# A change to a kernel

A Trainium2 kernel in raw Bass. Each change is traced through the code before it is run; then its result is given, and at the end why.

## The inputs

From the reference program:

~~~python
kernel_name = 'mk_rec_standalone_d1_rec_r8_8636de'
_drawn_inputs = setup_inputs
def setup_inputs(seed: int=0):
    np.random.seed(seed)
    _w = jnp.asarray
    def _rec_inputs():
        import jax
        import jax.numpy as jnp
        _rk = jax.random.key(seed)
        r_bottom_output = -0.000185639 + 0.999941 * jax.random.normal(jax.random.fold_in(_rk, 1), (2048, 27, 128), jnp.float32)
        return r_bottom_output
    r_bottom_output = _rec_inputs()
    def _L0_rec_setup():
        import jax, jax.numpy as jnp
        import numpy as np
        BATCH, NUM_INPUTS, EMB = (4096, 27, 128)
        TOP_SIZES = [1024, 1024, 512, 256, 1]
        INPUT_DIMS = NUM_INPUTS * (NUM_INPUTS - 1) // 2 + EMB + 1
        _TRIL_R, _TRIL_C = np.tril_indices(NUM_INPUTS, k=-1)
        key = jax.random.key(seed)
        ks = jax.random.split(key, 12)
        inp = {'bottom_output': jax.random.normal(ks[0], (BATCH, NUM_INPUTS, EMB), jnp.float32)}
        dims = [INPUT_DIMS] + TOP_SIZES
        for i in range(5):
            fan_in, fan_out = (dims[i], dims[i + 1])
            W = jax.random.normal(ks[1 + 2 * i], (fan_out, fan_in), jnp.float32) * np.sqrt(2.0 / (fan_in + fan_out))
            b = jax.random.normal(ks[2 + 2 * i], (fan_out,), jnp.float32) * np.sqrt(1.0 / fan_out)
            if i == 0:
                W = W.at[:, -1].set(0.0)
            inp[f'W{i}'] = W
            inp[f'b{i}'] = b
        return inp
    _L0_rec_all = _L0_rec_setup()
    _L0_rec_in = {k: v for k, v in _L0_rec_all.items() if k in ('W0', 'b0', 'W1', 'b1', 'W2', 'b2', 'W3', 'b3', 'W4', 'b4')}
    del _L0_rec_all
    return {'r_bottom_output': r_bottom_output, 'L0_rec_W0': _L0_rec_in['W0'], 'L0_rec_b0': _L0_rec_in['b0'], 'L0_rec_W1': _L0_rec_in['W1'], 'L0_rec_b1': _L0_rec_in['b1'], 'L0_rec_W2': _L0_rec_in['W2'], 'L0_rec_b2': _L0_rec_in['b2'], 'L0_rec_W3': _L0_rec_in['W3'], 'L0_rec_b3': _L0_rec_in['b3'], 'L0_rec_W4': _L0_rec_in['W4'], 'L0_rec_b4': _L0_rec_in['b4']}
def setup_inputs(seed=0):
    import zlib
    import numpy as np
    out = dict(_drawn_inputs(seed))
    spreads = {}
    factors = {'L0_rec_b0': 8.0, 'L0_rec_b1': 8.0, 'L0_rec_b2': 4.431}
    for name, (base, spread) in spreads.items():
        noise = np.random.default_rng([zlib.crc32(name.encode()), seed]).standard_normal(out[name].shape)
        drawn = base * np.exp(spread * noise) if base else spread * noise
        out[name] = jnp.asarray(drawn.astype(out[name].dtype))
    for name, factor in factors.items():
        out[name] = (out[name] * factor).astype(out[name].dtype)
    return out
~~~

## The kernel

This version passes the check below. Parts that the changes do not touch are left out, as marked.

~~~python
import numpy as np
import concourse.bass as bass
from concourse import mybir
from contextlib import ExitStack
BATCH, INPUTS, EMB = 2048, 27, 128
SIZES = [1024, 1024, 512, 256]
P = 128
CHUNK = 512
CHUNKS = BATCH // CHUNK
SUB = 128
SUBS = CHUNK // SUB
GROUP = 4
QUAD = P // GROUP
SLICE_GROUPS = 8
HALF_GROUPS = SLICE_GROUPS // 2
SCOLS = SLICE_GROUPS * GROUP * INPUTS
EVEN = INPUTS + INPUTS % 2
GCOLS = GROUP * EVEN
BANK = 512
SLICES_SUB = SUB // (GROUP * SLICE_GROUPS)
SLICES = SUBS * SLICES_SUB
HALVES = 2 * SLICES
APART = (INPUTS - 1) // 2
PAIR_TILES = 3
M_TILE = INPUTS // PAIR_TILES
PAIRS_TILE = M_TILE * APART
KT0 = 1 + PAIR_TILES
ZERO_ROW = PAIRS_TILE
XSLOTS = 4
KT1, KT2, KT3 = SIZES[0] // P, SIZES[1] // P, SIZES[2] // P
MT0, MT1, MT2, MT3 = (s // P for s in SIZES)
TILES = MT0 + MT1 + MT2 + MT3
# ... lines 33 to 39 stand in the diff
    rows[0] = np.arange(EMB)
    for t in range(PAIR_TILES):
        for i in range(PAIRS_TILE):
            m, k = M_TILE * t + i // APART, 1 + i % APART
            flat = (INPUTS + 1) * m + k
            if m == INPUTS - 1:
                r, c = k - 1, k + APART
            else:
                r, c = flat // INPUTS, flat % INPUTS
            hi, lo = max(r, c), min(r, c)
            rows[1 + t, i] = EMB + hi * (hi - 1) // 2 + lo
    rows[KT0 - 1, ZERO_ROW] = EMB + INPUTS * (INPUTS - 1) // 2
    return rows
def rec_program(nc, x_t, x0_t, w0, w1, w2, w3, w4, biases, b4, out):
# ... lines 54 to 57 left out
    with ctx:
        def sb(name, shape, dt=f32):
            return ctx.enter_context(nc.sbuf_tensor(name, shape, dt))
        def sem(name):
            return ctx.enter_context(nc.semaphore(name))
        with nc.sbuf_tensor("w0raw", [P, KT0, SIZES[0]], f32) as w0raw, \
                nc.sbuf_tensor("w2raw", [P, KT2 * SIZES[2]], f32) as w2raw, \
                nc.sbuf_tensor("w3raw", [P, KT3 * SIZES[3]], f32) as w3raw:
            pass
        w0l, w2l = sb("w0l", [P, KT0, SIZES[0]], f32r), sb("w2l", [P, KT2 * SIZES[2]], f32r)
        w3l = sb("w3l", [P, KT3 * SIZES[3]], f32r)
        w0h, w2h = sb("w0h", [P, KT0, SIZES[0]], f32r), sb("w2h", [P, KT2 * SIZES[2]], f32r)
        w3h = sb("w3h", [P, KT3 * SIZES[3]], f32r)
        w1s = sb("w1s", [P, 2, 2, KT1 * P], f32r)
        w1_parts = nc.dram_tensor("w1_parts", [MT1, P, 2, KT1 * P], f32, kind="Internal").ap()
        w4raw = sb("w4raw", [P, MT3, 1])
        w4s = sb("w4s", [P, MT3, 2], f32r)
        stage = sb("stage", [P, 2, LOAD])
        bias = sb("bias", [P, MT0 + MT1 + MT2 + MT3])
        bias4 = sb("bias4", [P, 1])
        ident = sb("ident", [P, P])
        xraw = sb("xraw", [P, XSLOTS, SCOLS])
        with nc.sbuf_tensor("xpad", [P, 2 * XSLOTS, SLICE_GROUPS * GROUP, QUAD], f32) as xpad:
            pass
        xs = sb("xs", [P, XSLOTS, 2, SLICE_GROUPS * GROUP, QUAD], f32r)
        x0raw = sb("x0raw", [P, CHUNK])
        grams2 = sb("grams2", [P, 2, SLICE_GROUPS, 2, INPUTS])
        grams = sb("grams", [P, SUB // GROUP, INPUTS])
        turned = sb("turned", [P, INPUTS, QUAD])
        sums = sb("sums", [P, INPUTS * INPUTS + APART])
        pairs = sb("pairs", [P, PAIR_TILES * PAIRS_TILE])
        featH, featL = sb("featH", [P, KT0, CHUNK], f32r), sb("featL", [P, KT0, CHUNK], f32r)
        h1h, h1l = sb("h1h", [P, MT0, CHUNK], f32r), sb("h1l", [P, MT0, CHUNK], f32r)
        h2h, h2l = sb("h2h", [P, 2, CHUNK], f32r), sb("h2l", [P, 2, CHUNK], f32r)
        act_out = sb("act_out", [P, 2, CHUNK])
        ysum = sb("ysum", [P, SUBS])
        y = sb("y", [P, CHUNKS * SUBS])
        H3 = MT0 - MT2
        work = ctx.enter_context(nc.psum_tensor("work", [P, 2, BANK], f32))
# ... lines 97 to 110 stand in the diff
        xpad_done = sem("xpad_done")
        xh_done, xl_done = sem("xh_done"), sem("xl_done")
        gram_done, grams_out, half_sums = sem("gram_done"), sem("grams_out"), sem("half_sums")
        turned_done, sums_done, pairs_done = sem("turned_done"), sem("sums_done"), sem("pairs_done")
        pairs_t, pairs_hi, pairs_lo = sem("pairs_t"), sem("pairs_hi"), sem("pairs_lo")
        dense_hi, dense_done = sem("dense_hi"), sem("dense_done")
        left_done, left_relu = sem("left_done"), sem("left_relu")
        left_hi, left_split = sem("left_hi"), sem("left_split")
        tile_done, relu_done = sem("tile_done"), sem("relu_done")
        hi_done, split_done = sem("hi_done"), sem("split_done")
        logits_done, ysum_done, y_done, out_done = sem("logits_done"), sem("ysum_done"), sem("y_done"), sem("out_done")
        def ge(eng, s, value):
            if not (isinstance(value, int) and value <= 0):
                eng.wait_ge(s, value)
        def at_first(c):
# ... lines 126 to 136 stand in the diff
            return 16 * (m // 2 + 1)
        def refilled(c, m):
            return 16 * (MT1 // 2 * (c - 1) + m // 2 + 1)
        EARLY = 2
        def nth(c, layer, m, more=True):
            if layer == 0 and m < EARLY:
                return m if at_first(c) else TILES * c + (m - EARLY if m == 0 else m)
            first = {0: 0, 1: MT0, 2: MT0 + MT1, 3: MT0 + MT1 + MT2 + (1 if more else 0)}
            return TILES * c + first[layer] + m
        def slot(layer, m, more=True):
            return nth(0, layer, m, more) % 2 if (layer, m) != (0, 1) else 1
# ... lines 148 to 172 stand in the diff
        LEFT_AFTER = SLICES - LEFT_AT
        def columns(c):
            return RIGHT if at_first(c) else slice(0, CHUNK)
        AHEAD = XSLOTS - 1
        def loads_at(m):
            return range(2 * m + 2 * XSLOTS + 2, min(2 * m + 2 * XSLOTS + 4, SLICES))
        def pair_bank(first):
            return acc[:, 2, :] if first else gps[:, 0, :]
        def first_banks(p):
            return acc[:, 0:2, :] if p % 2 else gps[:, :, :]
# ... lines 183 to 189 stand in the diff
                for step in range(step, step + steps):
                    if step in half_at:
                        on_half(half_at[step])
                    if step in turn_at:
                        on_turn(turn_at[step])
                step += 1
            for m in range(EARLY, MT0):
                passed(KT0)
                on_tile(0, m)
            for m in range(MT1):
                passed(KT1)
                on_tile(1, m)
                if m:
                    passed(MT2)
                after_tile(m)
            passed(MT2)
        @block.sync
        def _(sp):
            def load_x(g, p):
                n = SLICES * g + p
                if isinstance(g, int) and n < SLICES + XSLOTS:
                    ge(sp, xpad_done, n - XSLOTS + 1)
                elif p < XSLOTS:
                    sp.wait_ge(gram_done, 2 * (n - XSLOTS + 1))
                else:
                    sp.wait_ge(xl_done, parts(g, p - XSLOTS))
                sp.dma_start(xraw[:, p % XSLOTS, :], x_t[n, :, :]).then_inc(x_in[p % XSLOTS], 16)
            def load_x0(g):
                ge(sp, dense_done, g)
# ... lines 219 to 257 stand in the diff
                for m in range(MT1):
                    if c == 0:
                        keep_w1(m)
                        if m + 2 < MT1:
                            load_w1(m + 2)
                    elif m + 2 < MT1:
                        refill_w1(c, m + 2)
                    for p in loads_at(m) if more else []:
                        load_x(c + 1, p)
                    if later and m == 0:
                        load_x0(c + 2)
                if later:
                    for p in range(XSLOTS):
                        load_x(c + 2, p)
            for c in range(CHUNKS):
                body(c)
            sp.wait_ge(y_done, CHUNKS)
            sp.dma_start(out, y[:, :]).then_inc(out_done, 16)
            sp.wait_ge(out_done, 16)
        @block.gpsimd
        def _(pool):
            pool.memset(ident[:, :], 0.0).then_inc(ident_zero, 1)
# ... lines 280 to 305 stand in the diff
                n = HALVES * g + h
                act.wait_ge(gram_done, n + 1)
                if h % 2 == 0 and h >= 4:
                    act.wait_ge(half_sums, SLICES * (g - 1) + h // 2 - 1)
                at = h % 2 * HALF_GROUPS
                for q in range(GROUP):
                    rows = slice(q * QUAD, (q + 1) * QUAD)
                    src = gps[rows].rearrange("p b (g w) -> p (b g) w", w=2 * P)[:, :, 0:2 * GCOLS]
                    src = src.rearrange("p g (t c) -> p g t c", c=GCOLS)
                    last = act.activation(grams2[rows, h // 2 % 2, at:at + HALF_GROUPS, :, :],
                                          src[:, :, :, q * EVEN:q * EVEN + INPUTS], ACT.Copy)
                last.then_inc(grams_out, 1)
            def first_from_psum(p):
                act.wait_ge(gram_done, 2 * (p + 1))
                s = p // SLICES_SUB
                if p % SLICES_SUB == 0:
                    ge(act, turned_done, s - 1)
                at = p % SLICES_SUB * SLICE_GROUPS
                for q in range(GROUP):
                    rows = slice(q * QUAD, (q + 1) * QUAD)
                    src = first_banks(p)[rows, :, 0:HALF_GROUPS * GROUP * INPUTS]
                    src = src.rearrange("p b (g c) -> p b g c", c=GROUP * INPUTS)
                    dst = first_grams(s)[rows, at:at + SLICE_GROUPS, :].rearrange("p (b g) n -> p b g n", b=2)
                    last = act.activation(dst, src[:, :, :, q * INPUTS:(q + 1) * INPUTS], ACT.Copy)
                last.then_inc(grams_out, 2)
            def pairs_hi_part(g, s, first=False):
                act.wait_ge(pairs_t, SUBS * g + s + 1)
                dst = featH[0:PAIRS_TILE, 1:KT0, s * SUB:(s + 1) * SUB]
                src = pair_bank(first)[0:PAIRS_TILE, 0:PAIR_TILES * SUB].rearrange("p (t b) -> p t b", b=SUB)
                act.activation(dst, src, ACT.Copy).then_inc(pairs_hi, 1)
            def relu(c, layer, m, bank, more=True):
                n, row = nth(c, layer, m, more), [0, MT0, MT0 + MT1, MT0 + MT1 + MT2][layer] + m
                act.wait_ge(tile_done, n + 1)
                ge(act, split_done, n - 1)
                cols = columns(c) if layer == 0 else slice(0, CHUNK)
                act.activation(act_out[:, slot(layer, m, more), cols], bank[:, cols], ACT.Relu,
                               bias=bias[:, row:row + 1]).then_inc(relu_done, 1)
            def relu_left(m):
                act.wait_ge(left_done, m + 1)
                ge(act, left_split, m - 1)
                act.activation(act_out[:, m % 2, LEFT], work[:, m % 2, LEFT], ACT.Relu, bias=bias[:, m:m + 1])\
                   .then_inc(left_relu, 1)
# ... lines 348 to 384 stand in the diff
                        grams_from_psum(c + 1, h)
                def on_turn(s):
                    if more:
# ... lines 388 to 399 stand in the diff
                    relu(c + 1, 0, 0, work[:, 0, :])
                for m in range(MT3):
                    relu(c, 3, m, acc[:, m, :], more)
                if more:
# ... lines 404 to 409 stand in the diff
        def _(dve):
            for i in range(XSLOTS):
                dve.memset(xpad[:, 2 * i:2 * i + 2, :, INPUTS:], 0.0).then_inc(xpads_zero, 1)
            def input_parts(g, p):
                n = SLICES * g + p
                hi, lo = xs[:, p % XSLOTS, 0, :, 0:INPUTS], xs[:, p % XSLOTS, 1, :, 0:INPUTS]
                dve.wait_ge(x_in[p % XSLOTS], 16 * (SLICES // XSLOTS * g + p // XSLOTS + 1))
                ge(dve, gram_done, 2 * (n - XSLOTS + 1))
                dve.tensor_copy(hi, by_sample(xraw, p)).then_inc(xh_done, 1)
                dve.wait_ge(xh_done, parts(g, p))
                dve.tensor_tensor(lo, by_sample(xraw, p), hi.bitcast(f32), ALU.subtract).then_inc(xl_done, 1)
            def dense_parts(g):
# ... lines 422 to 424 left out
                dve.tensor_tensor(featL[:, 0, :], x0raw[:, :], featH[:, 0, :].bitcast(f32), ALU.subtract)\
                   .then_inc(dense_done, 1)
            def half_sum(g, p):
                n = SLICES * g + p
                dve.wait_ge(grams_out, 2 * (n + 1))
                ge(dve, turned_done, SUBS * g + p // SLICES_SUB)
                at = p % SLICES_SUB * SLICE_GROUPS
# ... lines 432 to 434 left out
            def choose_pairs(n):
# ... lines 436 to 438 left out
                once = bass.AP(v.tensor, v.offset, [v.ap[0], (INPUTS + 1, INPUTS), (1, APART)])
                dve.tensor_copy(pairs[:, :].rearrange("p (m k) -> p m k", k=APART), once).then_inc(pairs_done, 1)
            def first_pairs(s):
                dve.wait_ge(grams_out, 2 * SLICES_SUB * (s + 1))
# ... lines 443 to 446 left out
                dve.tensor_copy(sums[:, 0:INPUTS * INPUTS].rearrange("p (i j) -> p i j", j=INPUTS),
                                turned[:, :, 0:INPUTS]).then_inc(sums_done, 1)
                v = turned[:, 0, 0:APART]
                above = bass.AP(v.tensor, v.offset + APART + 1, [v.ap[0], (QUAD + 1, APART)])
                dve.tensor_copy(sums[:, INPUTS * INPUTS:], above).then_inc(sums_done, 1)
                choose_pairs(s)
            def pair_products(g, s):
                n = SUBS * g + s
                dve.wait_ge(half_sums, SLICES_SUB * (n + 1 - SUBS))
# ... lines 456 to 465 left out
                dve.tensor_tensor(sums[:, INPUTS * INPUTS:], above, below, ALU.add).then_inc(sums_done, 1)
                choose_pairs(n)
            def half_point(g, h):
                p = h // 2
                if h % 2 == 0:
                    if p + AHEAD < SLICES:
                        input_parts(g, p + AHEAD)
                else:
                    half_sum(g, p)
                    if p % SLICES_SUB == SLICES_SUB - 1:
                        pair_products(g, p // SLICES_SUB)
            def pairs_lo_part(g, s, first=False):
                dve.wait_ge(pairs_hi, SUBS * g + s + 1)
                at = slice(s * SUB, (s + 1) * SUB)
                src = pair_bank(first)[0:PAIRS_TILE, 0:PAIR_TILES * SUB].rearrange("p (t b) -> p t b", b=SUB)
                dve.tensor_tensor(featL[0:PAIRS_TILE, 1:KT0, at], src, featH[0:PAIRS_TILE, 1:KT0, at].bitcast(f32),
                                  ALU.subtract).then_inc(pairs_lo, 1)
            def split(c, layer, m, hi, lo, more=True):
                n, cols = nth(c, layer, m, more), columns(c) if layer == 0 else slice(0, CHUNK)
                full, hi, lo = act_out[:, slot(layer, m, more), cols], hi[:, cols], lo[:, cols]
                dve.wait_ge(relu_done, n + 1)
                dve.tensor_copy(hi, full).then_inc(hi_done, 1)
                dve.wait_ge(hi_done, n + 1)
                dve.tensor_tensor(lo, full, hi.bitcast(f32), ALU.subtract).then_inc(split_done, 1)
            def answers(c):
                dve.wait_ge(logits_done, c + 1)
                dve.tensor_reduce(ysum[:, :], acc[:, 3, 0:2 * SUBS].rearrange("p (s t) -> p s t", t=2),
                                  mybir.AxisListType.X, ALU.add).then_inc(ysum_done, 1)
                dve.wait_ge(ysum_done, c + 1)
                dve.tensor_scalar(y[:, c * SUBS:(c + 1) * SUBS], ysum[:, :], bias4[:, 0:1], None, ALU.add)\
                   .then_inc(y_done, 1)
            def split_left(m):
                full, hi, lo = act_out[:, m % 2, LEFT], h1h[:, m, LEFT], h1l[:, m, LEFT]
                dve.wait_ge(left_relu, m + 1)
# ... lines 500 to 505 stand in the diff
                dve.tensor_copy(xpad[:, p % (2 * XSLOTS), :, 0:INPUTS], by_sample(xraw, p)).then_inc(xpad_done, 1)
            dve.memset(featH[:, KT0 - 1, :].bitcast(f32), 0.0).then_inc(zero_done, 1)
            dve.memset(featL[:, KT0 - 1, :].bitcast(f32), 0.0).then_inc(zero_done, 1)
            dve.wait_ge(zero_done, 2)
# ... lines 510 to 518 stand in the diff
                if p > LEFT_AT:
                    split_left(p - LEFT_AT - 1)
                if p + PAD_AHEAD < SLICES:
# ... lines 522 to 537 stand in the diff
                        half_point(c + 1, h)
                def on_turn(s):
                    if more:
                        pairs_lo_part(c + 1, s)
                def on_tile(layer, m):
                    if layer == 0:
# ... lines 544 to 555 stand in the diff
                    split(c + 1, 0, 0, h1h[:, 0, :], h1l[:, 0, :])
                later = c + 2 < CHUNKS
                if later:
                    input_parts(c + 2, 0)
                for m in range(MT3):
                    split(c, 3, m, h2h[:, m, :], h2l[:, m, :], more)
                if later:
                    input_parts(c + 2, 1)
                if more:
                    split(c + 1, 0, 1, h1h[:, 1, :], h1l[:, 1, :])
                if later:
                    input_parts(c + 2, 2)
                if not more:
                    answers(c)
            for m in range(EARLY):
                split(0, 0, m, h1h[:, m, :], h1l[:, m, :])
            for c in range(CHUNKS):
                body(c, c + 1 < CHUNKS)
        @block.tensor
        def _(pe):
# ... lines 576 to 579 left out
            def first_gram(p):
                pe.wait_ge(xpad_done, p + 1)
                ge(pe, grams_out, 2 * (p - 1))
                for k in range(SLICE_GROUPS):
                    four = xpad[:, p % (2 * XSLOTS), k * GROUP:(k + 1) * GROUP, :]
                    at = k % HALF_GROUPS * GROUP * INPUTS
                    last = pe.matmul(first_banks(p)[:, k // HALF_GROUPS, at:at + GROUP * INPUTS],
                                     four.rearrange("p b n -> p (b n)"), four[:, :, 0:INPUTS], start=True, stop=True)
                last.then_inc(gram_done, 2)
            def gram_half(g, h, turned_before):
                n, p = HALVES * g + h, h // 2
                pe.wait_ge(xl_done, parts(g, p))
                pe.wait_ge(grams_out, n)
                pe.wait_ge(pairs_lo, SUBS * g + turned_before)
                for j in range(HALF_GROUPS):
                    k = h % 2 * HALF_GROUPS + j
                    four = slice(k * GROUP, (k + 1) * GROUP)
                    last = pe.matmul(gps[:, j // 2, j % 2 * 2 * P:j % 2 * 2 * P + 2 * GCOLS],
                                     xs[:, p % XSLOTS, 0, four, :].rearrange("p b n -> p (b n)"),
                                     xs[:, p % XSLOTS, :, four, 0:EVEN], start=True, stop=True)
                last.then_inc(gram_done, 1)
            def transpose_pairs(g, s, halves_before, first=False):
                pe.wait_ge(pairs_done, SUBS * g + s + 1)
                if first:
                    ge(pe, pairs_lo, s)
                else:
                    pe.wait_ge(grams_out, HALVES * g + halves_before)
                for t in range(PAIR_TILES):
                    last = pe.transpose(pair_bank(first)[0:PAIRS_TILE, t * SUB:(t + 1) * SUB],
                                        pairs[:, t * PAIRS_TILE:(t + 1) * PAIRS_TILE], ident[:, :])
                last.then_inc(pairs_t, 1)
            def layer0_products(m, samples, after_step=lambda: None):
                cols = slice(m * P, (m + 1) * P)
                for k in range(KT0):
                    rows = slice(0, P if k == 0 else PAIRS_TILE if k < KT0 - 1 else ZERO_ROW + 1)
                    last = product(work[:, m % 2, samples], w0h[rows, k, cols], w0l[rows, k, cols],
# ... lines 616 to 618 left out
                return last
            def layer0_left(m):
                if m == 0:
                    pe.wait_ge(w0_done, W0_LOADS)
                    pe.wait_ge(dense_done, 1)
                    pe.wait_ge(pairs_lo, SUBS // 2)
                ge(pe, left_relu, m - 1)
                layer0_products(m, LEFT).then_inc(left_done, 1)
            def layer0(c, m, after_step=lambda: None):
                if m == 0:
                    pe.wait_ge(dense_done, c + 1)
                    pe.wait_ge(pairs_lo, SUBS * (c + 1))
                if at_first(c) and m < EARLY:
                    pe.wait_ge(left_relu, MT0 - 1 + m)
                if m >= EARLY:
                    pe.wait_ge(relu_done, nth(c, 0, m) - 1)
                layer0_products(m, columns(c), after_step).then_inc(tile_done, 1)
# ... lines 636 to 642 stand in the diff
                if m == 0 and at_first(c):
                    pe.wait_ge(left_split, k + 1)
                if m == 0:
                    pe.wait_ge(split_done, nth(c, 0, max(k, EARLY)) + (k >= EARLY))
                cols = slice(k * P, (k + 1) * P)
                last = product(work[:, m % 2, :], w1s[:, m % 2, 0, cols], w1s[:, m % 2, 1, cols],
                               h1h[:, k, :], h1l[:, k, :], k == 0, k == KT1 - 1)
                if k == KT1 - 1:
# ... lines 651 to 656 stand in the diff
                                   k == 0, k == KT2 - 1)
                    if k == KT2 - 1:
                        last.then_inc(tile_done, 1)
                    after_step()
            def layer3(c, m):
                for k in range(KT3):
                    if m == 0:
                        pe.wait_ge(split_done, nth(c, 2, k) + 1)
                    cols = slice(k * SIZES[3] + m * P, k * SIZES[3] + (m + 1) * P)
                    last = product(acc[:, m, :], w3h[:, cols], w3l[:, cols], h1h[:, H3 + k, :], h1l[:, H3 + k, :],
                                   k == 0, k == KT3 - 1)
                last.then_inc(tile_done, 1)
            def layer4(c, more):
                pe.wait_ge(w4_done, 1)
                pe.wait_ge(split_done, nth(c, 3, MT3 - 1, more) + 1)
                for s in range(SUBS):
                    for k in range(MT3):
                        at = slice(s * SUB, (s + 1) * SUB)
                        dst = acc[:, 3, 2 * s:2 * s + 2]
                        pe.matmul(dst, h2h[:, k, at], w4s[:, k, :], start=k == 0, stop=False)
# ... lines 677 to 682 stand in the diff
                    transpose_pairs(0, (p - TRANSPOSE_AT) // SLICES_SUB, 0, True)
                if p >= LEFT_AT:
                    layer0_left(p - LEFT_AT)
            for m in range(LEFT_AFTER, MT0 - 1):
                layer0_left(m)
            transpose_pairs(0, SUBS - 1, 0, True)
            layer0_left(MT0 - 1)
# ... lines 690 to 705 stand in the diff
                    if c and m == EARLY:
                        layer4(c - 1, True)
                for m in range(MT1):
                    for k in range(KT1):
# ... lines 710 to 722 stand in the diff
                    layer0(c + 1, 1)
                else:
                    layer4(c, False)
            for c in range(CHUNKS):
                body(c, c + 1 < CHUNKS)
def kernel(**inputs):
# ... lines 729 to 731 left out
    W = [np.ascontiguousarray(inputs[f"L0_rec_W{i}"]) for i in range(5)]
    b = [np.ascontiguousarray(inputs[f"L0_rec_b{i}"]) for i in range(5)]
    xs = x.reshape(GROUP, QUAD, CHUNKS * SUBS, INPUTS, EMB)
    x_t = xs.transpose(2, 1, 0, 3, 4).reshape(CHUNKS * SLICES, SLICE_GROUPS * GROUP * INPUTS, EMB).transpose(0, 2, 1)
    x0_t = x[:, 0, :].reshape(P, CHUNKS, SUBS, EMB).transpose(1, 3, 2, 0).reshape(CHUNKS, EMB, CHUNK)
# ... lines 737 to 739 left out
    w1 = W[1].reshape(MT1, P, KT1, P).transpose(0, 3, 2, 1).reshape(MT1, P, KT1 * P)
    w2 = W[2].T.reshape(KT2, P, SIZES[2]).transpose(1, 0, 2).reshape(P, W2_LOADS, LOAD).transpose(1, 0, 2)
    w3 = W[3].T.reshape(KT3, P, SIZES[3]).transpose(1, 0, 2).reshape(P, KT3 * SIZES[3])
    w4 = W[4].reshape(MT3, P, 1).transpose(1, 0, 2)
    biases = np.concatenate([v.reshape(-1, P) for v in b[:4]]).T
# ... lines 745 to 749 left out
    args = [given("x_t", x_t), given("x0_t", x0_t), given("w0_t", w0), given("w1_t", w1), given("w2_t", w2),
            given("w3_t", w3), given("w4_t", w4), given("biases", biases), given("b4", b[4].reshape(1, 1))]
# ... lines 752 to 755 left out
~~~

## The check

Each version is built for the chip and then run in the instruction-level simulator with its race detector on. The run must end, and the outputs must be finite and agree with the reference within bounds. A version can fail by a data race, a semaphore race, a deadlock, NaN or inf, wrong values, a read of memory that it has not written, or a refusal by the build. The simulator fills memory that was never written with NaN and refuses most reads of bytes that still belong to an earlier tile.

## Change 1, to the kernel above

~~~diff
--- before.py
+++ after.py
@@ -33,7 +33,6 @@
 LOAD = 1024
 W0_LOADS = KT0
 W2_LOADS = KT2 * SIZES[2] // LOAD
-REST = W2_LOADS + 1
 assert SIZES[0] == KT1 * P == KT3 * SIZES[3] == LOAD and MT1 % 2 == 0 and SLICES % XSLOTS == 0
 def pair_features():
     rows = np.full((KT0, P), -1)
@@ -97,14 +96,17 @@
         acc = ctx.enter_context(nc.psum_tensor("acc", [P, 4, BANK], f32))
         gps = ctx.enter_context(nc.psum_tensor("gps", [P, 2, BANK], f32))
         small_in = sem("small_in")
-        w0_in, w23_in = [sem(f"w0_in{n}") for n in range(W0_LOADS)], [sem(f"w23_in{n}") for n in range(REST)]
+        w0_in = [sem(f"w0_in{n}") for n in range(W0_LOADS)]
+        w2_in, w3_in = [sem(f"w2_in{n}") for n in range(W2_LOADS)], sem("w3_in")
         w_in = [sem(f"w_in{i}") for i in range(2)]
         x_in = [sem(f"x_in{i}") for i in range(XSLOTS)]
         x0_in = sem("x0_in")
         ident_zero, ident_done, zero_done = sem("ident_zero"), sem("ident_done"), sem("zero_done")
-        xpads_zero, pads_done = sem("xpads_zero"), sem("pads_done")
+        xpads_zero = sem("xpads_zero")
         w0_hi, w0_done = sem("w0_hi"), sem("w0_done")
-        w_hi, w_done = sem("w_hi"), sem("w_done")
+        w1_hi, w1_done = sem("w1_hi"), sem("w1_done")
+        w2_hi, w2_done = sem("w2_hi"), sem("w2_done")
+        w3_hi, w3_done = sem("w3_hi"), sem("w3_done")
         w1_kept = [sem(f"w1_kept{i}") for i in range(2)]
         w1_in = [sem(f"w1_in{i}") for i in range(2)]
         w4_hi, w4_done = sem("w4_hi"), sem("w4_done")
@@ -126,11 +128,8 @@
             return isinstance(c, int) and c == 0
         def by_sample(buf, p):
             return buf[:, p % XSLOTS, :].rearrange("p (b n) -> p b n", n=INPUTS)
-        def w23(n):
-            if n == W2_LOADS:
-                return w3raw[:, :], w3h[:, :], w3l[:, :]
-            cols = slice(n * LOAD, (n + 1) * LOAD)
-            return w2raw[:, cols], w2h[:, cols], w2l[:, cols]
+        def w2_part(buf, n):
+            return buf[:, n * LOAD:(n + 1) * LOAD]
         def parts(g, p):
             return SLICES * (g - 1) + p + 1
         def kept(m):
@@ -148,25 +147,30 @@
         L0_STEPS = KT0 * (MT0 - EARLY)
         L1_STEPS = KT1 * MT1
         STEPS = L0_STEPS + L1_STEPS + MT2 * KT2
-        APART_STEPS, TURN_STEPS = 3, 6
         TURN_BEHIND = 10
-        half_at, turn_at, step = {}, {}, 1
-        for h in range(HALVES):
-            half_at[step] = h
-            sub, behind = divmod(h - TURN_BEHIND, 2 * SLICES_SUB)
-            if behind == 0 and sub >= 0:
-                turn_at[step + APART_STEPS] = sub
-                step += TURN_STEPS
-            else:
-                step += APART_STEPS
-        turn_at[STEPS - 6] = SUBS - 1
-        assert sorted(turn_at.values()) == list(range(SUBS)) and max(half_at) + 10 <= STEPS - 6
-        def before(step):
+        def plan(starts, gap, last):
+            half_at, turn_at, step = {}, {}, None
+            for h in range(HALVES):
+                step = starts[h] if h < len(starts) else step + 3
+                sub, behind = divmod(h - 1 - TURN_BEHIND, 2 * SLICES_SUB)
+                if behind == 0 and sub >= 0:
+                    turn_at[step] = sub
+                    step += gap
+                half_at[step] = h
+            turn_at[last] = SUBS - 1
+            assert sorted(turn_at.values()) == list(range(SUBS)) and max(half_at) < last < STEPS
+            return half_at, turn_at
+        plans = [plan([6, 11, 16, 21, 26], 2, STEPS - 1)] + [plan([1], 3, STEPS - 6)] * (CHUNKS - 2) + [({}, {})]
+        def before(c, step):
+            half_at, turn_at = plans[c]
             return (sum(x < step for x in half_at), sum(x < step for x in turn_at))
         LEFT, RIGHT = slice(0, CHUNK // 2), slice(CHUNK // 2, CHUNK)
-        W0_AFTER = [1, 3, 5, 7]
-        W23_AFTER = [11, 12, 13, 14, 15]
-        HI_BEHIND = 2
+        SMALL_AFTER = 3
+        W0_AFTER = [4, 6, 7, 9]
+        W0_HI_AFTER = [3, 5, 7, 9]
+        W0_LO_AT = [5, 6, 9, 10]
+        W4_AT = 10
+        WARM = 13
         PAD_AHEAD = 2
         TRANSPOSE_AT = SLICES_SUB + 2
         LEFT_AT = 2 * SLICES_SUB + 4
@@ -183,7 +187,8 @@
         def first_grams(s):
             return grams2[:, :, :, :, :].rearrange("p a g t n -> p (a g t) n") if s % 2 else grams[:, :, :]
         block = ctx.enter_context(nc.Block())
-        def interleave(on_half, on_turn, on_tile, after_tile):
+        def interleave(c, on_half, on_turn, on_tile, after_tile):
+            half_at, turn_at = plans[c]
             step = 0
             def passed(steps):
                 nonlocal step
@@ -219,39 +224,40 @@
                 sp.dma_start(x0raw[:, :], x0_t[g, :, :]).then_inc(x0_in, 16)
             def load_w1(m):
                 if m >= 2:
-                    sp.wait_ge(w_done, REST + m - 1)
+                    sp.wait_ge(w1_done, m - 1)
                 sp.dma_start(stage[:, m % 2, :], w1[m, :, :]).then_inc(w_in[m % 2], 16)
             def keep_w1(m):
-                sp.wait_ge(w_done, REST + m + 1)
+                sp.wait_ge(w1_done, m + 1)
                 sp.dma_start(w1_parts[m, :, :, :], w1s[:, m % 2, :, :].bitcast(f32)).then_inc(w1_kept[m % 2], 16)
             def refill_w1(c, m):
                 sp.wait_ge(w1_kept[m % 2], kept(m))
                 sp.wait_ge(tile_done, nth(c, 1, m - 2) + 1 if m >= 2 else nth(c - 1, 1, MT1 - 2 + m) + 1)
                 sp.dma_start(w1s[:, m % 2, :, :].bitcast(f32), w1_parts[m, :, :, :]).then_inc(w1_in[m % 2], 16)
-            load_x(0, 0)
-            sp.dma_start(w4raw[:, :, :], w4).then_inc(small_in, 16)
-            sp.dma_start(bias[:, :], biases).then_inc(small_in, 16)
-            sp.dma_start(bias4[:, :], b4.to_broadcast([P, 1])).then_inc(small_in, 16)
-            for p in range(1, SLICES):
+            for p in range(SLICES):
                 load_x(0, p)
+                if p == SMALL_AFTER:
+                    sp.dma_start(bias[:, :], biases).then_inc(small_in, 16)
+                    sp.dma_start(w4raw[:, :, :], w4).then_inc(small_in, 16)
+                    sp.dma_start(bias4[:, :], b4.to_broadcast([P, 1])).then_inc(small_in, 16)
                 if p in W0_AFTER:
                     n = W0_AFTER.index(p)
                     sp.dma_start(w0raw[:, n, :], w0[n, :, :]).then_inc(w0_in[n], 16)
-                if p == W0_AFTER[-1] + 1:
+                if p == W0_AFTER[-1] - 1:
                     load_x0(0)
-                if p in W23_AFTER:
-                    n = W23_AFTER.index(p)
-                    sp.dma_start(w23(n)[0], w2[n, :, :] if n < W2_LOADS else w3).then_inc(w23_in[n], 16)
+            for p in range(2):
+                load_x(1, p)
+            for m in range(2):
+                load_w1(m)
+            for p in range(2, XSLOTS):
+                load_x(1, p)
+            for n in range(W2_LOADS):
+                sp.dma_start(w2_part(w2raw, n), w2[n, :, :]).then_inc(w2_in[n], 16)
+            sp.dma_start(w3raw[:, :], w3).then_inc(w3_in, 16)
             load_x0(1)
-            for p in range(XSLOTS):
-                load_x(1, p)
             def body(c):
                 more, later = c + 1 < CHUNKS, c + 2 < CHUNKS
-                for m in range(2):
-                    if c == 0:
-                        load_w1(m)
-                    else:
-                        refill_w1(c, m)
+                for m in range(2 if c else 0):
+                    refill_w1(c, m)
                 if more:
                     for p in range(XSLOTS, 2 * XSLOTS + 2):
                         load_x(c + 1, p)
@@ -280,26 +286,6 @@
             pool.wait_ge(ident_zero, 1)
             pool.affine_select(out=ident[:, :], in_=ident[:, :], compare_op=ALU.not_equal, fill=1.0, base=0,
                                pattern=[[-1, P]], channel_multiplier=1).then_inc(ident_done, 1)
-            def w1_lo(m):
-                pool.wait_ge(w_hi, REST + m + 1)
-                pool.tensor_tensor(w1s[:, m % 2, 1, :], stage[:, m % 2, :], w1s[:, m % 2, 0, :].bitcast(f32),
-                                   ALU.subtract).then_inc(w_done, 1)
-            for n in range(W0_LOADS):
-                pool.wait_ge(w0_hi, n + 1)
-                pool.tensor_tensor(w0l[:, n, :], w0raw[:, n, :], w0h[:, n, :].bitcast(f32), ALU.subtract)\
-                    .then_inc(w0_done, 1)
-            def w23_lo(n):
-                raw, hi, lo = w23(n)
-                pool.wait_ge(w_hi, n + 1)
-                pool.tensor_tensor(lo, raw, hi.bitcast(f32), ALU.subtract).then_inc(w_done, 1)
-            for n in range(REST - 1):
-                w23_lo(n)
-            pool.wait_ge(gram_done, 2 * SLICES)
-            for i in range(XSLOTS):
-                pool.memset(xs[:, i, :, :, INPUTS:].bitcast(f32), 0.0).then_inc(pads_done, 1)
-            w23_lo(REST - 1)
-            for m in range(MT1):
-                w1_lo(m)
         @block.scalar
         def _(act):
             def grams_from_psum(g, h):
@@ -348,37 +334,38 @@
             def w0_hi_part(n):
                 act.wait_ge(w0_in[n], 16)
                 act.activation(w0h[:, n, :], w0raw[:, n, :], ACT.Copy).then_inc(w0_hi, 1)
-            def w23_hi(n):
-                act.wait_ge(w23_in[n], 16)
-                raw, hi, _ = w23(n)
-                act.activation(hi, raw, ACT.Copy).then_inc(w_hi, 1)
-            def w1_hi(m):
+            def w2_hi_part(n):
+                act.wait_ge(w2_in[n], 16)
+                act.activation(w2_part(w2h, n), w2_part(w2raw, n), ACT.Copy).then_inc(w2_hi, 1)
+            def w3_hi_part():
+                act.wait_ge(w3_in, 16)
+                act.activation(w3h[:, :], w3raw[:, :], ACT.Copy).then_inc(w3_hi, 1)
+            def w1_hi_part(m):
                 act.wait_ge(w_in[m % 2], kept(m))
                 if m >= 2:
                     act.wait_ge(tile_done, nth(0, 1, m - 2) + 1)
                     act.wait_ge(w1_kept[m % 2], kept(m - 2))
-                else:
-                    act.wait_ge(tile_done, nth(0, 0, EARLY) + 1)
-                act.activation(w1s[:, m % 2, 0, :], stage[:, m % 2, :], ACT.Copy).then_inc(w_hi, 1)
-            act.wait_ge(small_in, 48)
-            act.activation(w4s[:, :, 0:1], w4raw[:, :, :], ACT.Copy).then_inc(w4_hi, 1)
+                act.activation(w1s[:, m % 2, 0, :], stage[:, m % 2, :], ACT.Copy).then_inc(w1_hi, 1)
             act.wait_ge(zero_done, 2)
             for p in range(SLICES):
                 first_from_psum(p)
                 if p >= TRANSPOSE_AT and (p - TRANSPOSE_AT) % SLICES_SUB == 0:
                     pairs_hi_part(0, (p - TRANSPOSE_AT) // SLICES_SUB, True)
-                if p - HI_BEHIND in W0_AFTER:
-                    w0_hi_part(W0_AFTER.index(p - HI_BEHIND))
+                if p in W0_HI_AFTER:
+                    w0_hi_part(W0_HI_AFTER.index(p))
+                if p == W4_AT:
+                    act.wait_ge(small_in, 48)
+                    act.activation(w4s[:, :, 0:1], w4raw[:, :, :], ACT.Copy).then_inc(w4_hi, 1)
                 if p >= LEFT_AT:
                     relu_left(p - LEFT_AT)
-                if p - HI_BEHIND in W23_AFTER:
-                    w23_hi(W23_AFTER.index(p - HI_BEHIND))
-            w23_hi(REST - 2)
+                if p == SLICES - 2:
+                    w1_hi_part(0)
             for m in range(LEFT_AFTER, MT0 - 1):
                 relu_left(m)
+                if m == LEFT_AFTER:
+                    w1_hi_part(1)
             pairs_hi_part(0, SUBS - 1, True)
             relu_left(MT0 - 1)
-            w23_hi(REST - 1)
             def body(c, more):
                 def on_half(h):
                     if more:
@@ -388,12 +375,16 @@
                         pairs_hi_part(c + 1, s)
                 def on_tile(layer, m):
                     relu(c, layer, m, work[:, m % 2, :])
-                    if c == 0 and layer == 0 and m < EARLY + 2:
-                        w1_hi(m - EARLY)
+                    if c == 0 and layer == 0 and m == EARLY:
+                        w2_hi_part(2)
+                    if c == 0 and layer == 0 and m == EARLY + 1:
+                        w2_hi_part(3)
                 def after_tile(m):
                     if c == 0 and m + 2 < MT1:
-                        w1_hi(m + 2)
-                interleave(on_half, on_turn, on_tile, after_tile)
+                        w1_hi_part(m + 2)
+                    if c == 0 and m == 1:
+                        w3_hi_part()
+                interleave(c, on_half, on_turn, on_tile, after_tile)
                 for m in range(MT2):
                     relu(c, 2, m, acc[:, m, :])
                 if more:
@@ -404,6 +395,7 @@
                     relu(c + 1, 0, 1, work[:, 1, :])
             for m in range(EARLY):
                 relu(0, 0, m, work[:, m, :])
+                w2_hi_part(m)
             for c in range(CHUNKS):
                 body(c, c + 1 < CHUNKS)
         @block.vector
@@ -500,6 +492,21 @@
                 dve.tensor_copy(hi, full).then_inc(left_hi, 1)
                 dve.wait_ge(left_hi, m + 1)
                 dve.tensor_tensor(lo, full, hi.bitcast(f32), ALU.subtract).then_inc(left_split, 1)
+            def w0_lo_part(n):
+                dve.wait_ge(w0_hi, n + 1)
+                dve.tensor_tensor(w0l[:, n, :], w0raw[:, n, :], w0h[:, n, :].bitcast(f32), ALU.subtract)\
+                   .then_inc(w0_done, 1)
+            def w1_lo_part(m):
+                dve.wait_ge(w1_hi, m + 1)
+                dve.tensor_tensor(w1s[:, m % 2, 1, :], stage[:, m % 2, :], w1s[:, m % 2, 0, :].bitcast(f32),
+                                  ALU.subtract).then_inc(w1_done, 1)
+            def w2_lo_part(n):
+                dve.wait_ge(w2_hi, n + 1)
+                dve.tensor_tensor(w2_part(w2l, n), w2_part(w2raw, n), w2_part(w2h, n).bitcast(f32), ALU.subtract)\
+                   .then_inc(w2_done, 1)
+            def w3_lo_part():
+                dve.wait_ge(w3_hi, 1)
+                dve.tensor_tensor(w3l[:, :], w3raw[:, :], w3h[:, :].bitcast(f32), ALU.subtract).then_inc(w3_done, 1)
             def pad_input(p):
                 dve.wait_ge(x_in[p % XSLOTS], 16 * (p // XSLOTS + 1))
                 ge(dve, gram_done, 2 * (p - 2 * XSLOTS + 1))
@@ -510,9 +517,6 @@
             dve.wait_ge(xpads_zero, XSLOTS)
             for p in range(PAD_AHEAD):
                 pad_input(p)
-            dve.wait_ge(w4_hi, 1)
-            dve.tensor_tensor(w4s[:, :, 1:2], w4raw[:, :, :], w4s[:, :, 0:1].bitcast(f32), ALU.subtract)\
-               .then_inc(w4_done, 1)
             for p in range(SLICES):
                 if p > TRANSPOSE_AT and (p - TRANSPOSE_AT) % SLICES_SUB == 1:
                     pairs_lo_part(0, (p - TRANSPOSE_AT) // SLICES_SUB, True)
@@ -522,16 +526,23 @@
                     pad_input(p + PAD_AHEAD)
                 if p >= SLICES_SUB and p % SLICES_SUB == 0:
                     first_pairs(p // SLICES_SUB - 1)
-                if p == LEFT_AT - 2:
+                if p in W0_LO_AT:
+                    w0_lo_part(W0_LO_AT.index(p))
+                if p == LEFT_AT - 1:
                     dense_parts(0)
+                    dve.wait_ge(w4_hi, 1)
+                    dve.tensor_tensor(w4s[:, :, 1:2], w4raw[:, :, :], w4s[:, :, 0:1].bitcast(f32), ALU.subtract)\
+                       .then_inc(w4_done, 1)
+                if LEFT_AT < p < SLICES - 1:
+                    input_parts(1, p - LEFT_AT - 1)
+            w1_lo_part(0)
             first_pairs(SUBS - 1)
             for m in range(LEFT_AFTER - 1, MT0 - 2):
                 split_left(m)
             pairs_lo_part(0, SUBS - 1, True)
             for m in range(MT0 - 2, MT0):
                 split_left(m)
-            for p in range(AHEAD):
-                input_parts(1, p)
+            input_parts(1, 2)
             def body(c, more):
                 def on_half(h):
                     if more:
@@ -544,12 +555,20 @@
                         split(c, 0, m, h1h[:, m, :], h1l[:, m, :])
                         if c and m == EARLY + 1:
                             answers(c - 1)
+                        if c == 0 and m == EARLY:
+                            w1_lo_part(1)
                     else:
                         split(c, 1, m, h2h[:, m % 2, :], h2l[:, m % 2, :])
                 def after_tile(m):
                     if more and m == 0:
                         dense_parts(c + 1)
-                interleave(on_half, on_turn, on_tile, after_tile)
+                    if c == 0 and m + 2 < MT1:
+                        w1_lo_part(m + 2)
+                    if c == 0 and m % 2 == 0:
+                        w2_lo_part(m // 2)
+                    if c == 0 and m == MT1 - 1:
+                        w3_lo_part()
+                interleave(c, on_half, on_turn, on_tile, after_tile)
                 for m in range(MT2):
                     split(c, 2, m, h1h[:, H3 + m, :], h1l[:, H3 + m, :])
                 if more:
@@ -636,7 +655,7 @@
             def layer1(c, m, k):
                 if k == 0:
                     if at_first(c):
-                        pe.wait_ge(w_done, REST + m + 1)
+                        pe.wait_ge(w1_done, m + 1)
                     else:
                         pe.wait_ge(w1_in[m % 2], refilled(c, m))
                     pe.wait_ge(relu_done, nth(c, 1, m) - 1)
@@ -651,6 +670,8 @@
                     last.then_inc(tile_done, 1)
             def layer2(c, k, after_step):
                 pe.wait_ge(split_done, nth(c, 1, k) + 1)
+                if c == 0 and k % 2 == 0:
+                    pe.wait_ge(w2_done, k // 2 + 1)
                 for m in range(MT2):
                     cols = slice(k * SIZES[2] + m * P, k * SIZES[2] + (m + 1) * P)
                     last = product(acc[:, m, :], w2h[:, cols], w2l[:, cols], h2h[:, k % 2, :], h2l[:, k % 2, :],
@@ -677,6 +698,8 @@
                         last = pe.matmul(dst, h2l[:, k, at], w4s[:, k, :], start=False, stop=k == MT3 - 1)
                 last.then_inc(logits_done, 1)
             pe.wait_ge(ident_done, 1)
+            for _ in range(WARM):
+                pe.transpose(acc[:, 3, 0:P], ident[:, :], ident[:, :])
             for p in range(SLICES):
                 first_gram(p)
                 if p >= TRANSPOSE_AT and (p - TRANSPOSE_AT) % SLICES_SUB == 0:
@@ -690,16 +713,15 @@
             for m in range(EARLY):
                 layer0(0, m)
             def body(c, more):
+                half_at, turn_at = plans[c]
                 step = 0
                 def after_step():
                     nonlocal step
                     if more and step in half_at:
-                        gram_half(c + 1, half_at[step], before(step)[1])
+                        gram_half(c + 1, half_at[step], before(c, step)[1])
                     if more and step in turn_at:
-                        transpose_pairs(c + 1, turn_at[step], before(step)[0])
+                        transpose_pairs(c + 1, turn_at[step], before(c, step)[0])
                     step += 1
-                if c == 0:
-                    pe.wait_ge(pads_done, XSLOTS)
                 for m in range(EARLY, MT0):
                     layer0(c, m, after_step)
                     after_step()
@@ -710,13 +732,12 @@
                         layer1(c, m, k)
                         after_step()
                     if m:
-                        if m == 1:
-                            pe.wait_ge(w_done, W2_LOADS)
                         layer2(c, m - 1, after_step)
                 layer2(c, KT2 - 1, after_step)
                 if more:
                     layer0(c + 1, 0)
-                pe.wait_ge(w_done, REST)
+                if c == 0:
+                    pe.wait_ge(w3_done, 1)
                 for m in range(MT3):
                     layer3(c, m)
                 if more:
~~~

### Trace

1. The diff, hunk by hunk.
- `REST` is removed.
- Semaphores: `w23_in`, `w_hi`, `w_done` split into `w2_in`, `w3_in`, `w1_/w2_/w3_hi`, `w1_/w2_/w3_done`; `pads_done` goes.
- `w23` becomes `w2_part`.
- `half_at`/`turn_at` become per-chunk `plans`; `W0_AFTER` changes; new `SMALL_AFTER`, `W0_HI_AFTER`, `W0_LO_AT`, `W4_AT`, `WARM`.
- `interleave` takes `c`.
- SP: loads reordered; `load_x(1, 0..3)`, `load_w1(0..1)`, w2 and w3 follow the slice loop.
- GpSimd: all lo-part subtractions, the `xs` pad memsets and `wait_ge(gram_done, 2 * SLICES)` go.
- ScalarE: new hi parts; `w1_hi_part` loses its `tile_done` wait for m < 2; the `small_in` wait moves to p == 10.
- VectorE: gains the lo parts; `input_parts(1, 0..1)` move into the slice loop.
- TensorE: `w1_done`, `w2_done`, `w3_done` waits; 13 transposes into `acc[:, 3]`; the `pads_done` wait goes.

2. Constants. SLICES = 16, HALVES = 32, SLICES_SUB = 4, XSLOTS = 4, EVEN = 28, QUAD = 32, LEFT_AT = 12, LEFT_AFTER = 4, TRANSPOSE_AT = 6. L0_STEPS = 24, L1_STEPS = 64, STEPS = 24 + 64 + 32 = 120.

3. How does `xs` lie over `xpad`? `xpad` is freed by `pass`, and `xs` is allocated next. Each is 8 × 32 × 32 × 4 = 32 KiB a partition. The waits of `input_parts` on `gram_done` and the `xpad[...INPUTS:]` memsets counted by `xpads_zero` fit the reading that `xs[:, i, 0]` is `xpad` slot 2i and `xs[:, i, 1]` is slot 2i+1, as with `w0l` over `w0raw`.

4. Do the early `input_parts` overwrite slices that `first_gram` still reads? `LEFT_AT < p < SLICES - 1` gives p = 13, 14, so `input_parts(1, 0)` and `(1, 1)`. For (1, 0): n = 16, `gram_done >= 2 * (16 - 4 + 1)` = 26, slices 0..12 done. It writes `xpad` slots 0, 1, last used by slices 8, 9. For (1, 1): `gram_done >= 28`; slots 2, 3 held slices 10, 11. For (1, 2): 30, slices through 14; slots 4, 5 held slices 12, 13. Slot 3 of `xs` (slices 14, 15) waits for 32. Later `pad_input` calls write slots 6 and 7 only (slices 14, 15 at p = 12, 13). Every overwrite is covered.

5. Who writes the pad columns of `xs` now? `gram_half` reads `xs[:, p % XSLOTS, 0, four, :]`, all 32 columns, as stationary operand, and `xs[:, p % XSLOTS, :, four, 0:EVEN]`, columns 0..27, as moving operand. `input_parts` writes only `0:INPUTS`, columns 0..26. The only write of columns 27..31 under the name `xs` was `pool.memset(xs[:, i, :, :, INPUTS:]...)`, which is removed. What remains is `dve.memset(xpad[:, 2 * i:2 * i + 2, :, INPUTS:], 0.0)`, under the name `xpad`. The bytes hold zeros and are ordered: the memsets precede `dve.wait_ge(xpads_zero, XSLOTS)`, then `xl_done` gates TensorE. The question is ownership: those bytes were last written as `xpad`, never as `xs`. The check states that most reads of bytes still belonging to an earlier tile are refused. The passing code rewrote zeros over existing zeros after `gram_done >= 32`, which points to this rule. For `w0l`, `w2l`, `w3l` every byte is written under the new name before it is read. If `xs` did not overlap `xpad`, the columns would be unwritten instead. Under either layout the first `gram_half(1, 0, ...)`, at step 6 of chunk 0, reads bytes `xs` never wrote.

6. Does the run reach that point? Prologue cycle check.
- SP `load_x(0, p)` waits `xpad_done >= p - 3`; w0 loads follow p = 4, 6, 7, 9; x0 follows p = 8.
- ScalarE `w0_hi_part(0)` at p = 3 needs the load after x slice 4, which needs `xpad_done >= 1`, met at once. Part 3 at p = 9 needs SP past p = 9, `xpad_done >= 6`, issued by VectorE at p = 3.
- VectorE `w0_lo_part` at p = 5, 6, 9, 10 needs ScalarE at p = 3, 5, 7, 9, whose grams need pads 3, 5, 7, 9, issued two trips ahead. No cycle forms.
- `input_parts(1, 0)` at p = 13 needs `x_in[0] >= 80`; `load_x(1, 0)` waits `xpad_done >= 13`, given at p = 10. `gram_done >= 26` needs pad 12 and TensorE past p = 12.
- `input_parts(1, 1)` at p = 14 needs `first_gram(13)`, behind `layer0_left(0)`: `w0_done` 4 (p = 10), `dense_done` (p = 11), `pairs_lo >= 2` (p = 11). All earlier on VectorE.
- `w1_hi_part(0)` at ScalarE p = 14 needs `load_w1(0)`, after `load_x(1, 1)` with `xpad_done >= 14`. Met. `w2_in` loads follow `load_x(1, 3)`, `xpad_done >= 16`. Met.
The prologue ends.

7. `small_in`. ScalarE waits for 48 at p == 10, before `relu_left(0)` at p = 12 reads `bias`. `bias4` is read on VectorE after its `w4_hi` wait. A full 48 counts all three DMAs.

8. Warm-up transposes write `acc[:, 3, 0:P]` after `ident_done`. Bank 3 is next written by `layer2` on the same engine; the Trainium skill, PSUM — Partial Sum Buffer, states that matmuls complete in program order. No other engine touches bank 3 before then, since `first_banks` and `pair_bank` use banks 0..2.

9. Plan 0. Halves at 6, 11, 16, 21, 26, then +3: h = 10 at 44; h = 11 puts turn 0 at 47, the half at 49; h = 18 at 70; turn 1 at 73, h = 19 at 75; h = 26 at 96; turn 2 at 99, h = 27 at 101; h = 31 at 113 < 119 < 120. The assert holds. Plan 1 reproduces the old one: h = 10 at 31, turn at 34, h = 11 at 37.

10. w1, w2, w3 chains. `w1_hi_part(m + 2)` waits for tile m and `w1_kept`; `w1_lo_part` follows `w1_hi`. `layer2(0, k)` needs `w2_done >= k // 2 + 1`, given in `after_tile(k)`, directly after split (1, k) and before the four steps of `layer2(k - 1)`... in `interleave` those `passed(MT2)` steps come first and do not depend on `layer2(k)`. `w3_lo_part` comes at `after_tile(7)`, before `layer3`. `w1_lo_part(1)` reads `w1_hi >= 2`, given in the ScalarE prologue. The in-place subtractions over `w0raw`, `w2raw`, `w3raw` run after the hi copies through the `_hi` semaphores. These events lie after step 6 in any case.

11. Weighing. Waits, counts and PSUM banks close wherever traced, and no space is added. The removed GpSimd block took with it the only write of `xs[..., 27:32]` under that name, and the first `gram_half` reads those columns on every schedule. The values there would be zero, so if the simulator tracks raw freed tensors loosely the version would pass; the stated rule makes a refused read of an earlier tile's bytes the expected first failure.

Verdict before the run: it reads memory that it has not written, or goes out of bounds (chance of passing: 33 in 100).

### Result

The version read memory that it had not written, or went out of bounds.

~~~text
RuntimeError: Attempt to read data for sbuf tensor xs (id: 24) accessed memory that's potentially conflicting with
  - xpad (line 79, 
~~~

## Trying a fix

Step 5 already found this fault. The message's "sbuf tensor xs (id: 24)" is the operand of `gram_half`, and "xpad (line 79" names the earlier holder of its padding columns 27 to 31; the message is cut after that line number. The removed Pool memsets must be supplied again, per slot, behind the `gram_done` wait of `input_parts`.

~~~diff
--- before.py
+++ after.py
@@ -408,4 +408,7 @@
                 dve.wait_ge(x_in[p % XSLOTS], 16 * (SLICES // XSLOTS * g + p // XSLOTS + 1))
                 ge(dve, gram_done, 2 * (n - XSLOTS + 1))
+                if g == 1 and p < XSLOTS:
+                    dve.memset(xs[:, p, :, :, INPUTS:].bitcast(f32), 0.0).then_inc(xpads_zero, 1)
+                    dve.wait_ge(xpads_zero, XSLOTS + p + 1)
                 dve.tensor_copy(hi, by_sample(xraw, p)).then_inc(xh_done, 1)
                 dve.wait_ge(xh_done, parts(g, p))
~~~

Each `xs` slot now gets zeros under its own name in both parts before `xl_done` lets `gram_half` read it. The waits of 26, 28, 30 and 32 on `gram_done` cover the last `xpad` readers of slots 0 to 3. `xpads_zero` climbs from 4 to 8, in slot order, and the earlier wait for 4 has passed by then. No space is added. The remaining risk is a second fault in the reordered weight chains, which the first stop may have hidden. Chance of passing: 82 in 100.

The patched version passed the check.

The run confirms that writing the pads as `xs` satisfies the check and that no second fault shows; it was not run on a chip. In memory the patch writes zeros over zeros already ordered through `xl_done`, so it mainly quiets the check. It gives up part of the change: the four memsets return, now on VectorE. Each adds a wait on `xpads_zero`, whose need no run tested alone.

## Why change 1 failed

The rule comes from the check and its message: most reads of bytes that still belong to an earlier tensor are refused, whatever values they hold. Before the change the Pool memsets, counted by `pads_done`, took columns 27 to 31 over for `xs` before the first `gram_half`. Since `xs` lies over `xpad`, as the `gram_done` waits imply, those bytes were already zero and ordered through `xpads_zero` and `xl_done`, so only the checker objects.

The trace in hindsight. Step 5 decided it. The message settles the overlap of `xs` and `xpad`, inferred in step 3, and the doubt in step 11 about loose tracking of freed tensors. It does not print the reading instruction; `gram_half` is an inference in step 5 and in the try alike. Step 10 is false in "These events lie after step 6 in any case": the subtractions over `w0raw`, `w1_lo_part(0)`, `w1_hi_part(0)` and `w1_hi_part(1)` run in the prologue, and `w1_lo_part(1)` at step 4. Step 10 also first places `after_tile(k)` directly after split (1, k); for k of 1 or more `passed(MT2)` comes first, as the step then says itself. Step 4 calls the `pad_input` calls at p = 12, 13 later, but both precede `input_parts(1, 0)` on VectorE, and no `pad_input` follows it. The patched version passed, which agrees with steps 6 and 9, where the prologue and the plans were found to close.

To carry over. When a change removes a write to a buffer allocated over a freed one, compare the bytes its readers take with the bytes written under the buffer's own name; for most reads, zeros left under the old name do not satisfy the simulator.
